# A change to a kernel

A Trainium2 kernel in raw Bass. Each change is traced through the code before it is run; then its result is given, and at the end why.

## The inputs

From the reference program:

~~~python
kernel_name = 'mk_adj_ffn_d4_adj_r2_01db31'
~~~

The reference program's inputs, by name, type and shape:

~~~text
x: float32 [2048, 128]
adj: int32 [2048, 2048]
L0_gnn_W: float32 [128, 128]
L0_gnn_a: float32 [256, 1]
L0_ffn_Wg: float32 [128, 8]
L0_ffn_bg: float32 [8]
L0_ffn_W1: float32 [8, 128, 256]
L0_ffn_b1: float32 [8, 256]
L0_ffn_W2: float32 [8, 256, 128]
L0_ffn_b2: float32 [8, 128]
L1_gnn_W: float32 [128, 128]
L1_gnn_a: float32 [256]
L1_ffn_W_in: float32 [128, 644]
L1_ffn_conv_w: float32 [384, 4]
L1_ffn_conv_b: float32 [384]
L1_ffn_dt_bias: float32 [4]
L1_ffn_A_log: float32 [4]
L1_ffn_D: float32 [4]
L1_ffn_norm_w: float32 [256]
L1_ffn_W_out: float32 [256, 128]
L1_ffn_W_lin: float32 [128, 128]
L1_ffn_b_lin: float32 [128]
L2_gnn_weight: float32 [256, 128]
L2_gnn_bias: float32 [128]
L2_ffn_Wg: float32 [8, 128]
L2_ffn_bg: float32 [8]
L2_ffn_W1: float32 [8, 512, 128]
L2_ffn_b1: float32 [8, 512]
L2_ffn_W2: float32 [8, 128, 512]
L2_ffn_b2: float32 [8, 128]
L3_gnn_W: float32 [128, 128]
L3_gnn_a: float32 [256, 1]
L3_gnn_wtrans: float32 [256, 128]
L3_ffn_W_fx: float32 [512, 128]
L3_ffn_b_fx: float32 [512]
L3_ffn_W_x: float32 [512, 128]
L3_ffn_b_x: float32 [512]
L3_ffn_W_slice: float32 [64, 64]
L3_ffn_b_slice: float32 [64]
L3_ffn_temperature: float32 [1, 8, 1, 1]
L3_ffn_hy_in_w: float32 [1168, 512]
L3_ffn_hy_conv_w: float32 [640, 3]
L3_ffn_hy_conv_b: float32 [640]
L3_ffn_hy_dt_bias: float32 [8]
L3_ffn_hy_A_log: float32 [8]
L3_ffn_hy_D: float32 [8]
L3_ffn_hy_fcD_w: float32 [8, 512]
L3_ffn_hy_norm_w: float32 [512]
L3_ffn_hy_out_w: float32 [512, 512]
L3_ffn_out_w: float32 [128, 512]
L3_ffn_out_b: float32 [128]
~~~

## The kernel

This version passes the check below. Parts that the changes do not touch are left out, as marked.

~~~python
from contextlib import ExitStack
import numpy as np
import concourse.bass as bass
from concourse import mybir
F32 = mybir.dt.float32
BF16 = mybir.dt.bfloat16
F32R = mybir.dt.float32r
I32 = mybir.dt.int32
ALU = mybir.AluOpType
ACT = mybir.ActivationFunctionType
AX = mybir.AxisListType
P = 128
N = 2048
D = 128
NT = N // P
NG = N // 512
# ... lines 17 to 20 left out
E = 8
# ... lines 22 to 31 left out
NS = 64
SH = 8
SG = 64
SI = 512
HYP = 2 * SI + 2 * NS + 2 * SH
STAGES = ["gnn0", "moe0", "gnn1", "mamba", "sage", "moe2", "gnn3", "slice"]
def program(nc, t, outs):
    with ExitStack() as ctx:
        def sb(name, shape, dt=F32):
            return ctx.enter_context(nc.sbuf_tensor(name, shape, dt))
# ... lines 42 to 48 left out
        def later(name, count):
            return reused[name][1] + count
        def S(name):
            name = reused.get(name, (name,))[0]
            if name not in sems:
                sems[name] = ctx.enter_context(nc.semaphore(name))
            return sems[name]
        x = sb("x", [P, NT, D])
        hT = sb("hT", [P, N])
        adjT = sb("adjT", [P, NT, N], BF16)
        ps = ctx.enter_context(nc.psum_tensor("ps", [P, 8, 512], F32))
        ident = sb("ident", [P, P])
        zeros = sb("zeros", [P, 256], BF16)
# ... lines 62 to 80 left out
        rowrec = sb("rowrec", [P, 2, 4])
# ... lines 82 to 88 left out
        big = sb("big", [P, 8 * N])
        scaled = big[:, 0:4096].rearrange("p (b n) -> p b n", b=AHEAD)
        PR = big[:, 4096:6144].rearrange("p (b n) -> p b n", b=SLOTS)
        att = big[:, 6144:7168].rearrange("p (b i d) -> p b i d", b=2, d=D)
        elu = big[:, 7168:8192].rearrange("p (b i d) -> p b i d", b=2, d=D)
        att_pos = big[:, 5 * N:5 * N + 1024].rearrange("p (b i d) -> p b i d", b=2, d=D)
# ... lines 95 to 100 left out
        expert_in = sb("expert_in", [P, 2048])
# ... lines 102 to 105 left out
        first = sb("first", [P, E])
        b1_T = {"L0": sb("b1_T0", [P, E * 2]), "L2": sb("b1_T2", [P, E * 4])}
        b2 = sb("b2", [E, 2, D])
        top = sb("top", [P, 8, NT, E])
# ... lines 110 to 141 left out
        after = sb("after", [P, P])
        ones = sb("ones", [P, P])
# ... lines 144 to 165 left out
        def in_adj(n, rows=P):
            a_o[0] += n
            assert a_o[0] <= NT * N // 2
            return adj_words[0:rows, a_o[0] - n:a_o[0]]
        wx_h = expert_in[0:NS, 0:SH * D].rearrange("p (h d) -> p h d", h=SH)
        o6 = SH * D
        ws_T, bx_T = expert_in[0:NS, o6:o6 + SG], expert_in[0:NS, o6 + SG:o6 + SG + SH]
        o6 += SG + SH
        bs_b, temp_b = expert_in[:, o6:o6 + SG], expert_in[:, o6 + SG:o6 + SG + SH]
# ... lines 175 to 179 left out
        hy_small = in_adj(4 * SH).rearrange("p (q h) -> p q h", q=4)
        hy_fcD = in_adj(4 * SH).rearrange("p (k h) -> p k h", k=4)
        hy_nw = in_adj(4)
# ... lines 183 to 190 stand in the diff
        st_T = in_adj(4 * SG).rearrange("p (k g) -> p k g", k=4)
        block_o = in_adj(4 * P).rearrange("p (k g) -> p k g", k=4)
        slice_w = in_adj(4 * D).rearrange("p (k d) -> p k d", k=4)
        hc_raw = in_adj(6 * 66).rearrange("p (q l) -> p q l", q=6)
# ... lines 195 to 198 left out
        hy_a = in_adj(SI, SG)
        hy_cbm = in_adj(2 * SG, SG).rearrange("p (s l) -> p s l", s=2)
        hy_dt = in_adj(6 * 2 * SH, SG).rearrange("p (q h) -> p q h", q=6)
# ... lines 202 to 222 stand in the diff
                return y_rows[:, i, :]
            return h_all[:, i, :] if n == 7 else h_ring[:, i % 8, :]
        def norm_stats(dve, n, c):
            if n == 0:
                dve.wait_ge(S(f"x_in{c}"), 16)
            else:
                dve.wait_ge(S("x_updates"), need[STAGES[n - 1]] + UPDATES[STAGES[n - 1]] // NG * (c + 1))
            for i in range(4 * c, 4 * c + 4):
                dve.bn_stats(stats[:, i, :], x[:, i, :]).then_inc(S("stats"), 1)
# ... lines 232 to 237 stand in the diff
            pool.tensor_scalar(std[:, tiles], mean_var[:, tiles, 1], EPS, None, ALU.add).then_inc(S("std"), 1)
            pool.wait_ge(S("std"), NG * n + c + 1)
            pool.tensor_tensor(rstd[:, tiles], std[:, tiles], power[:, :], ALU.pow).then_inc(S("rstd"), 1)
        def norm_std(act, n, c):
            tiles = slice(4 * c, 4 * c + 4)
            act.wait_ge(S("mean_var"), NT * n + 4 * (c + 1))
            act.activation(std[:, tiles], mean_var[:, tiles, 1], ACT.Sqrt, bias=EPS).then_inc(S("std"), 1)
        def norm_ring_free(eng, n, c):
            if c >= 2 and n != 4:
# ... lines 247 to 253 stand in the diff
            dve.scalar_tensor_tensor(shift[:, tiles], mean_var[:, tiles, 0], -1.0, rstd[:, tiles],
                                     ALU.mult, ALU.mult).then_inc(S("shift"), 1)
            norm_ring_free(dve, n, c)
            for i in range(4 * c, 4 * c + 2):
                dve.tensor_scalar(norm_row(n, i), x[:, i, :], mean_var[:, i, 0:1], rstd[:, i:i + 1],
                                  ALU.subtract, ALU.mult).then_inc(S("h_rows"), 1)
        def norm_scalar(act, n, c):
            act.wait_ge(S("shift"), NG * n + c + 1)
            norm_ring_free(act, n, c)
            for i in range(4 * c + 2, 4 * c + 4):
                act.activation(norm_row(n, i), x[:, i, :], ACT.Identity, bias=shift[:, i:i + 1],
                               scale=rstd[:, i:i + 1]).then_inc(S("h_rows_act"), 1)
        def warm(pe, bank, count):
            pe.wait_ge(S("zeros"), 1)
            for _ in range(count):
                pe.matmul(ps[:, bank, 0:256], zeros[:, 0:P], zeros[:, 0:256], start=True, stop=True)
        def norm_tensor(pe, n, c, bank):
            for i in range(4 * c, 4 * c + 4):
                if i < 4 * c + 2:
                    pe.wait_ge(S("h_rows"), 8 * n + 2 * c + i % 4 + 1)
                else:
                    pe.wait_ge(S("h_rows_act"), 8 * n + 2 * c + i % 4 - 1)
                pe.transpose(ps[:, bank, (i % 4) * P:(i % 4 + 1) * P], norm_row(n, i), ident[:, :])\
                    .then_inc(S("h_turned"), 1)
        def norm_turned(act, n, c, bank):
            act.wait_ge(S("h_turned"), NT * n + 4 * (c + 1))
            act.copy(hT[:, c * 512:(c + 1) * 512], ps[:, bank, :]).then_inc(S("hT"), 1)
        def hT_ready(eng, n, c=NG - 1):
            eng.wait_ge(S("hT"), NG * n + c + 1)
        GAT = {"L0": 0, "L1": 1, "L3": 2}
        VAL = {"L0": [0], "L1": [1], "L3": [2, 3]}
        SEG0 = {"L0": 0, "L1": NG, "L3": 2 * NG}
# ... lines 286 to 306 left out
        def gat_tensor(pe, L, n):
# ... lines 308 to 340 left out
            pe.transpose(ps[0:NT, 0, 0:P], scores[:, 1, :], ident[:, :]).then_inc(S("scores_turned"), 1)
            pe.wait_ge(S("extremes"), l + 1 if L != "L3" else 4)
# ... lines 343 to 346 left out
            def spread_rise(k, c, sign):
                pe.wait_ge(S("Rcol"), SEG0[L] // NG + sign + 1)
# ... lines 349 to 352 left out
                for i in range(4):
                    mm = pe.matmul(ps[:, 6 + k % 2, i * P:(i + 1) * P],
                                   Rcol[:, sign, 4 * c + i:4 * c + i + 1].to_broadcast([P, P]), ident[:, :],
                                   start=True, stop=True)
# ... lines 357 to 363 stand in the diff
                        pe.wait_ge(S("neg_kept"), NG)
                else:
                    pe.wait_ge(S("acc_read"), k - 1)
                b0 = 2 * (k % 2)
                for j in range(NT):
# ... lines 369 to 377 left out
                    for i in range(4):
                        mm = pe.matmul(ps[:, b0 + i // 2, i % 2 * VC:(i % 2 + 1) * VC],
# ... lines 380 to 392 stand in the diff
                act.wait_ge(S("values"), NG * l + c + 1)
                b0, w = value_banks(c), D + 2
                act.copy(scores[:, :, 4 * c:4 * c + 4].rearrange("p s (b k) -> p b k s", k=2),
# ... lines 396 to 414 left out
            for s in range(PASSES[L]):
                sign = -1.0 if s else 1.0
                act.wait_ge(S("rise_at"), SEG0[L] // NG + s + 1)
                act.activation(Rcol[:, s, :], rise_at[:, s, :], ACT.Exp, bias=0.0 if s else -SHIFT,
                               scale=sign * RISE).then_inc(S("Rcol"), 1)
                act.wait_ge(S("s2_rel"), SEG0[L] // NG + s + 1)
                act.activation(KF[:, s, :], s2_rel[:, s, :], ACT.Exp, bias=0.0 if s else SHIFT, scale=sign)\
# ... lines 422 to 432 stand in the diff
                    at = NT * k + j
                    if at >= AHEAD:
                        act.wait_ge(S("weights"), at - AHEAD + 1)
                    act.activation(scaled[:, j % AHEAD, :], ps[:, 6 + k % 2, :], ACT.Identity, bias=0.0,
# ... lines 437 to 443 stand in the diff
                            norm_scalar(act, n + 1, c - 1)
                    if j == 4 and (c >= 2 and sign == 0 and L != "L3" or c and sign == 1):
                        turned = c - 1 if sign else c - 2
# ... lines 447 to 462 stand in the diff
            if L == "L0":
# ... lines 464 to 471 left out
            dve.tensor_reduce(extremes[:, 0:1], ps[0:NT, 0, 0:P], AX.X, ALU.max).then_inc(S("extremes"), 1)
            if L == "L3":
                dve.tensor_reduce(extremes[:, 1:2], ps[0:NT, 0, 0:P], AX.X, ALU.min).then_inc(S("extremes"), 1)
# ... lines 475 to 489 left out
            def weigh(k, c, sign, j):
                at = NT * k + j
# ... lines 492 to 499 left out
            def attend(k, c, sign):
                dve.wait_ge(S("weights_used"), NT * (k + 1))
# ... lines 502 to 509 left out
                dve.tensor_tensor(by_pair(out[:, c % 2, :, :]), pair(b0, 0, D),
                                  rowrec[:, k % 2, :].rearrange("p (b k) -> p b k", k=2).unsqueeze(3)
                                  .to_broadcast([P, 2, 2, D]), ALU.mult).then_inc(S(name), 1)
                dve.sem_inc(S("acc_read"), 1)
                if L == "L3" and sign == 1:
# ... lines 515 to 550 stand in the diff
                            gate_sums(dve, 0, c - 2, 4 + c % 2)
                            hT_low(dve, 0, c - 2)
# ... lines 553 to 562 stand in the diff
            norm_vector(dve, n + 1, NG - 1)
            if L == "L0":
# ... lines 565 to 600 left out
        def moe_tensor(pe, L, n):
# ... lines 602 to 609 left out
            def up(jj, item, extra=0):
                i, s, c, k = item
                at = jj * per + (base + i + extra)
# ... lines 613 to 655 left out
            for i in range(per):
# ... lines 657 to 660 left out
                if (s, k) == (1, HC[L] - 1):
                    pe.wait_ge(S("comb8"), later("comb8", 16 * (m + 1)))
                    pe.matmul(ps[:, c, :], b2[:, m, :], comb8[:, c * 512:(c + 1) * 512], start=False, stop=False,
                              skip_group_check=True).then_inc(S("mixing"), 1)
# ... lines 665 to 669 left out
        def moe_scalar(act, L, n):
# ... lines 671 to 676 left out
            with act.Fori(0, E // 2) as jj:
                def high(i):
                    at = jj * per + (base + i)
# ... lines 680 to 682 left out
                for i, s, c, k in items:
                    at = jj * per + (base + i)
                    act.wait_ge(S("up"), at + 1)
                    act.wait_ge(S("h_lo"), at + 1)
                    act.sem_inc(S("seen"), 1)
# ... lines 688 to 698 left out
        def moe_vector(dve, L, n):
# ... lines 700 to 702 left out
            def step(ins):
# ... lines 704 to 779 left out
                    pool.sem_inc(S("seen"), 1)
# ... lines 781 to 821 left out
        NQ = len(PARTS)
# ... lines 823 to 851 left out
                    pe.sem_inc(S("seen"), 1)
# ... lines 853 to 983 left out
            def body(g, last):
                def copy_turned(i):
                    on_chunk(act, g, "m_yT_turned", i)
                    on_chunk(act, g, "m_out", i - 2)
                    act.copy(y_T[:, i % 2, :], ps[:, 3, 0:DI]).then_inc(S("m_yT"), 1)
                def tail(i):
                    on_chunk(act, g, "m_square", i - 1)
                    act.activation(y_square[:, :], y_gated[:, i % 2, :], ACT.Square,
                                   accum_out=sumsq[:, bass.ds(g * 4 + i, 1)]).then_inc(S("m_square"), 1)
                    on_chunk(act, g, "m_out", i)
                    act.copy(y_rows[:, bass.ds(g * 4 + i, 1), :], ps[:, 3, DI:DI + D]).then_inc(S("m_y_rows"), 1)
                for i in range(4):
                    if not (last and i == 3):
                        decays(g, i + 1)
                    if i >= 1:
                        copy_turned(i - 1)
                    if not last and i < NQ:
                        seed(g, i)
                    if not last and i >= 1:
                        tanh(g, i - 1)
                    if i >= 1:
                        tail(i - 1)
                if not last:
                    rows(g)
                if g:
                    norm_scalar(act, n + 1, g - 1)
                copy_turned(3)
                tail(3)
# ... lines 1012 to 1022 left out
            def body(g, last):
                for i in range(4):
                    on_chunk(pool, g, "m_rows", i)
                    on_chunk(pool, g, "m_y_parts", i - 2)
                    on_chunk(pool, g, "m_x_decayed", i - 2)
                    x3 = xb_rows[:, i, 0:DI].rearrange("p (h d) -> p h d", h=NH)
                    pool.tensor_tensor(x_dt[:, i % 2, :].rearrange("p (h d) -> p h d", h=NH), x3,
                                       heads(g, dts[:, 3, :], i, HD), ALU.mult).then_inc(S("m_x_dt"), 1)
                    on_chunk(pool, g, "m_y_skip", i - 2)
                    pool.tensor_tensor(x_skip[:, i % 2, :].rearrange("p (h d) -> p h d", h=NH), x3,
                                       small_in[:, 2, :].unsqueeze(2).to_broadcast([P, NH, HD]), ALU.mult)\
                        .then_inc(S("m_x_skip"), 1)
                    on_chunk(pool, g, "m_x_dt", i)
                    on_chunk(pool, g, "m_decay", i)
                    on_chunk(pool, g, "m_state_new", i - 2)
                    last_row = decay[:, i % 2, :].rearrange("p (h l) -> p h l", h=NH)[:, :, P - 1]
                    pool.tensor_tensor(x_decayed[:, i % 2, :].rearrange("p (h d) -> p h d", h=NH),
                                       x_dt[:, i % 2, :].rearrange("p (h d) -> p h d", h=NH),
                                       last_row.unsqueeze(2).to_broadcast([P, NH, HD]), ALU.mult)\
                        .then_inc(S("m_x_decayed"), 1)
                    if not (last and i >= 2):
                        tri_times(g, i + 2)
                    if i == 1 and g:
                        roots(g - 1)
                    if i == 3 and g:
                        norm_pool(pool, n + 1, g - 1)
# ... lines 1049 to 1062 left out
        def mamba_vector(dve, n):
# ... lines 1064 to 1136 left out
            def body(g, last):
# ... lines 1138 to 1268 left out
        def sage_vector(dve, n):
# ... lines 1270 to 1293 left out
            for i in range(NT):
                b, c, q = i % 2, i // 4, i % 4
                dve.wait_ge(S("g_sums"), i + 1)
                dve.reciprocal(sage_rec[:, b:b + 1], ps[:, b, 3 * D:PW]).then_inc(S("g_rec"), 1)
# ... lines 1298 to 1301 left out
                dve.scalar_tensor_tensor(x[:, i, :], sage_sum[:, b, :], sage_rec[:, b:b + 1],
                                         x[:, i, :], ALU.mult, ALU.add).then_inc(S("x_updates"), 1)
# ... lines 1304 to 1308 left out
                if q == 3:
                    norm_stats(dve, n + 1, c)
            gate_sums(dve, 1, NG - 2, 4 + NG % 2)
            hT_low(dve, 1, NG - 2)
# ... lines 1313 to 1320 stand in the diff
            "m_zd": NT, "m_z_tanh": NT, "m_z_gate": NT, "m_dt_raw": NT, "m_dt_bias": 2, "m_dt_abs": 1,
            "m_dt_exp": 1, "m_dt_ln": 1, "m_dA": 1, "m_cum": 1, "m_carry": 1, "m_y_a": NT, "m_state_aged": NT}
        signals = """
            y_A_min y_block y_cb y_cbm y_clear y_conv y_conv_in y_dec y_dec_cb y_dt y_dt_abs y_dt_in y_exp
            y_fD y_gT y_gT_w y_gated y_halved y_ln y_mix y_normed y_o y_q y_raw y_rms y_rows y_slice_w
            y_spans y_ss y_t y_tanh y_tap y_tdA y_turned y_y y_z y_z_in y_z_tanh""".split()
# ... lines 1327 to 1384 stand in the diff
            for k in range(4):
                mm = pe.matmul(ps[:, 6, k * P:(k + 1) * P], wfx_T[:, k * P:(k + 1) * P], A_T[:, k * P:(k + 1) * P],
                               start=True, stop=True)
# ... lines 1388 to 1394 stand in the diff
            mm.then_inc(S("y_dt_in"), 1)
            for q, w in HPARTS:
                c0 = SI + q * P if q < 4 else 2 * SI + (q - 4) * NS
# ... lines 1398 to 1405 left out
            pe.wait_ge(S("s_loaded"), later("s_loaded", S_LOADED))
            pe.matmul(ps[0:SG, 4, :], after[0:SG, 0:SG], hy_tdA[:, 0, :], start=True, stop=True)\
                .then_inc(S("y_spans"), 1)
            pe.matmul(ps[0:SG, 5, :], before[:, :], hy_tdA[:, 1, :], start=True, stop=True).then_inc(S("y_spans"), 1)
# ... lines 1410 to 1437 left out
            pe.wait_ge(S("y_block"), after_mamba("y_block", 3))
# ... lines 1439 to 1442 left out
            for c in range(NG):
                for i in range(4):
                    at = (4 * c + i) * P
                    for k in range(4):
                        mm = pe.matmul(ps[:, 4 + c, i * P:(i + 1) * P], sw_T[:, k, at:at + P], slice_w[:, k, :],
# ... lines 1448 to 1480 stand in the diff
            act.activation(hy_small[0:SG, 1, :], hy_small[0:SG, 1, :], ACT.Exp).then_inc(S("y_exp"), 1)
            act.wait_ge(S("y_exp"), after_mamba("y_exp", 2))
            act.activation(hy_dt[:, 3, :], hy_dt[:, 2, :], ACT.Ln, bias=1.0).then_inc(S("y_ln"), 1)
            act.wait_ge(S("y_conv_in"), after_mamba("y_conv_in", 1))
            act.wait_ge(S("y_clear"), after_mamba("y_clear", 2))
            act.copy(hc_raw[:, 0:4, 2:66], ps[:, 3, 0:256].rearrange("p (q l) -> p q l", q=4)).then_inc(S("y_raw"), 1)
# ... lines 1487 to 1490 left out
            act.activation(hc_tanh[0:NS, 4:6, :], hc[0:NS, 4:6, :], ACT.Tanh).then_inc(S("y_tanh"), 1)
            act.wait_ge(S("y_z_in"), after_mamba("y_z_in", 1))
            act.activation(hz, ps[0:SG, 0, :], ACT.Tanh, scale=0.5).then_inc(S("y_z_tanh"), 1)
            for s in range(2):
                act.wait_ge(S("y_spans"), after_mamba("y_spans", s + 1))
                act.activation(hy_dec[:, s, :], ps[0:SG, 4 + s, :], ACT.Exp).then_inc(S("y_dec"), 1)
            act.wait_ge(S("y_turned"), after_mamba("y_turned", 1))
            act.copy(hx_rows, ps[0:SG, 6, :]).then_inc(S("y_rows"), 1)
# ... lines 1499 to 1501 left out
            act.activation(hy_ss[:, 0:1], hy_ss[:, 0:1], ACT.Sqrt, scale=1.0 / SI, bias=EPS).then_inc(S("y_rms"), 1)
# ... lines 1503 to 1569 stand in the diff
            dve.tensor_scalar(hy_small[:, 1, :], hy_small[:, 1, :], 88.0, None, ALU.min).then_inc(S("y_A_min"), 1)
            dve.wait_ge(S("s_norm"), later("s_norm", 1))
            dve.tensor_scalar(sn_rec, ps[:, 5, :], 1e-5, None, ALU.add).then_inc(S("s_q"), 1)
# ... lines 1573 to 1579 stand in the diff
            for k in range(4):
                for s in range(2):
                    r = slice(s * 64, s * 64 + 64)
# ... lines 1583 to 1610 left out
            for k in (2, 0, 1):
                at = {2: 0, 0: 6, 1: 12}[k]
# ... lines 1613 to 1696 left out
        need = {}
        total = 0
        for s in STAGES:
            need[s] = total
            total += UPDATES[s]
        x_total = total
# ... lines 1703 to 1709 stand in the diff
                pool.sem_inc(S(name), n)
# ... lines 1711 to 1727 left out
        def _(sp):
# ... lines 1729 to 1757 left out
            for c in range(parts):
                sp.wait_ge(S("x_updates"), x_total - parts + c + 1)
                tiles = slice(c * NT // parts, (c + 1) * NT // parts)
# ... lines 1761 to 1777 left out
        def _(act):
            for s in STAGES:
# ... lines 1780 to 1787 left out
                if s == "slice":
                    slice_scalar(act, NORMS[s])
        @block.tensor
# ... lines 1791 to 1798 stand in the diff
                    moe_tensor(pe, "L" + s[3], NORMS[s])
# ... lines 1800 to 1822 left out
    for L in ("L0", "L2"):
# ... lines 1824 to 1871 left out
~~~

## The check

Each version is built for the chip and then run in the instruction-level simulator with its race detector on. The run must end, and the outputs must be finite and agree with the reference within bounds. A version can fail by a data race, a semaphore race, a deadlock, NaN or inf, wrong values, a read of memory that it has not written, or a refusal by the build. The simulator fills memory that was never written with NaN and refuses most reads of bytes that still belong to an earlier tile.

## Change 1, to the kernel above

~~~diff
--- before.py
+++ after.py
@@ -183,8 +183,8 @@
         hy_out = in_adj(4 * SI).rearrange("p (k n) -> p k n", k=4)
         wo_T = in_adj(4 * D).rearrange("p (k d) -> p k d", k=4)
         ob_b = in_adj(D)
-        logit_w = in_adj(SI)
-        logit_c = in_adj(SI)
+        logit_w = expert_in[:, 1168:1168 + SI]
+        logit_c = top[:, :, :, :].rearrange("p r i e -> p (r i e)")[:, 0:SI]
         A_T = in_adj(SI)
         q_rows = in_adj(SI)
         sn_rec = in_adj(SI)
@@ -202,21 +202,22 @@
         hy_fD = in_adj(SH, SG)
         hy_ss = in_adj(2, SG)
         sw_T = big[:, 0:4 * N].rearrange("p (k n) -> p k n", k=4)
-        o5 = 5 * N
+        o5 = 5 * N + 1024
         s_logit = big[:, o5:o5 + 1024].rearrange("p (b n) -> p b n", b=2)
-        s_exp = big[:, o5 + 1024:o5 + 2048].rearrange("p (b n) -> p b n", b=2)
-        s_sw = big[:, o5 + 2048:o5 + 3072].rearrange("p (b n) -> p b n", b=2)
-        s_acc = big[:, o5 + 3072:o5 + 3584]
-        s_hT = big[:, o5 + 3584:o5 + 4096].rearrange("p (i n) -> p i n", n=P)
-        s_h = big[:, o5 + 4096:o5 + 4608].rearrange("p (i d) -> p i d", d=D)
+        s_exp = big[:, o5 + 1024:o5 + 2560].rearrange("p (b n) -> p b n", b=3)
+        s_sw = big[:, o5 + 2560:o5 + 4096].rearrange("p (b n) -> p b n", b=3)
+        s_acc = big[:, o5 + 4096:o5 + 4608]
         h_all = big[:, 4 * N:5 * N].rearrange("p (i d) -> p i d", d=D)
         hz, hy_b, hy_mix = (Gf[0:SG, N + q * SI:N + (q + 1) * SI] for q in range(3))
-        hy_tdA, hy_dec = s_logit[0:SG], s_exp[0:SG]
+        hy_tdA, hy_dec = s_logit[0:SG], s_exp[0:SG, 0:2]
         s_max = sb("s_max", [P, 2, SH])
         s_sum = sb("s_sum", [P, 2, SH])
         s_rec = sb("s_rec", [P, 2, SH])
         before = sb("before", [SG, SG])
         low = sb("low", [SG, SG])
+        ones_bf = sb("ones_bf", [P, P], BF16)
+        c_rest = sb("c_rest", [P, SI])
+        c_parts = sb("c_parts", [P, SI], BF16)
         block = ctx.enter_context(nc.Block())
         def norm_row(n, i):
             if n == 4:
@@ -232,6 +233,8 @@
             for i in range(4 * c, 4 * c + 4):
                 dve.wait_ge(S("stats"), NT * n + i + 1)
                 dve.bn_aggr(mean_var[:, i, :], stats[:, i, :]).then_inc(S("mean_var"), 1)
+        def rooted_by_pool(n, c):
+            return n == 4 or n == 7 and c == NG - 1
         def norm_pool(pool, n, c):
             tiles = slice(4 * c, 4 * c + 4)
             pool.wait_ge(S("mean_var"), NT * n + 4 * (c + 1))
@@ -247,7 +250,7 @@
                 eng.wait_ge(S("h_turned"), NT * n + 4 * (c - 1))
         def norm_vector(dve, n, c):
             tiles = slice(4 * c, 4 * c + 4)
-            if n != 4:
+            if not rooted_by_pool(n, c):
                 dve.wait_ge(S("std"), NG * n + c + 1)
                 dve.reciprocal(rstd[:, tiles], std[:, tiles]).then_inc(S("rstd"), 1)
             dve.wait_ge(S("rstd"), NG * n + c + 1)
@@ -357,7 +360,10 @@
                 mm.then_inc(S("R"), 1)
             segments = gat_segments(L)
             spread_rise(*segments[0])
-            warm(pe, 0, 12)
+            if L == "L3":
+                slice_weights_tensor(pe)
+            else:
+                warm(pe, 0, 12)
             for k, c, sign in segments:
                 if k - SEG0[L] < 2:
                     if L == "L3":
@@ -380,13 +386,20 @@
                                        PR[:, j % SLOTS, i * P:(i + 1) * P], G[:, sign, j, :],
                                        start=(j == 0 and i % 2 == 0), stop=(j == NT - 1), skip_group_check=True)
                     mm.then_inc(S("weights_used"), 1)
+            if L == "L3":
+                return
             if L == "L0":
                 gates(pe, 0, n + 1, NG - 2, 4 + NG % 2)
                 pe.wait_ge(S("gate_sums"), NG - 2)
-            warm(pe, 4 + (NG - 1) % 2, 40 if L == "L3" else 30)
+            warm(pe, 4 + (NG - 1) % 2, 30)
             norm_tensor(pe, n + 1, NG - 1, 4 + (NG - 1) % 2)
             if L == "L0":
                 gates(pe, 0, n + 1, NG - 1, 4 + (NG - 1) % 2)
+        def exponential(act, L, c):
+            if L == "L1":
+                return
+            act.wait_ge(S("att"), {"L0": 0, "L3": 2 * NG}[L] + c + 1)
+            act.activation(elu[:, c % 2, :, :], att[:, c % 2, :, :], ACT.Exp).then_inc(S("elu"), 1)
         def gat_scalar(act, L, n):
             l = GAT[L]
             def keep(c):
@@ -422,11 +435,6 @@
                     .then_inc(S("KF"), 1)
                 act.activation(F[:, s, :], s2_rel[:, s, :], ACT.Exp, scale=sign * SLOPE).then_inc(S("F"), 1)
             act.wait_ge(S("KF"), SEG0[L] // NG + PASSES[L])
-            def exponential(c):
-                if L == "L1":
-                    return
-                act.wait_ge(S("att"), {"L0": 0, "L3": 2 * NG}[L] + c + 1)
-                act.activation(elu[:, c % 2, :, :], att[:, c % 2, :, :], ACT.Exp).then_inc(S("elu"), 1)
             for k, c, sign in gat_segments(L):
                 act.wait_ge(S("R"), k + 1)
                 for j in range(NT):
@@ -437,7 +445,7 @@
                                    scale=KF[:, sign, j:j + 1]).then_inc(S("scaled"), 1)
                     if c and sign == 0:
                         if j == 8:
-                            exponential(c - 1)
+                            exponential(act, L, c - 1)
                         if j == 13:
                             norm_std(act, n + 1, c - 1)
                         if j == 15:
@@ -447,16 +455,36 @@
                         norm_turned(act, n + 1, turned, 4 + turned % 2)
                         if L == "L0":
                             hT_high(act, n + 1, turned)
-            if L != "L3":
-                norm_turned(act, n + 1, NG - 2, 4 + (NG - 2) % 2)
+            if L == "L3":
+                return
+            norm_turned(act, n + 1, NG - 2, 4 + (NG - 2) % 2)
             if L == "L0":
                 hT_high(act, n + 1, NG - 2)
-            exponential(NG - 1)
+            exponential(act, L, NG - 1)
             norm_std(act, n + 1, NG - 1)
             norm_scalar(act, n + 1, NG - 1)
             norm_turned(act, n + 1, NG - 1, 4 + (NG - 1) % 2)
             if L == "L0":
                 hT_high(act, n + 1, NG - 1)
+        def add_rows(dve, L, c):
+            tiles = slice(4 * c, 4 * c + 4)
+            at = {"L0": 0, "L1": NG, "L3": 2 * NG}[L] + c + 1
+            dve.wait_ge(S("att"), at)
+            if L == "L1":
+                dve.tensor_tensor(x[:, tiles, :], x[:, tiles, :], att[:, c % 2, :, :], ALU.add)\
+                    .then_inc(S("x_updates"), 1)
+            else:
+                dve.scalar_tensor_tensor(x[:, tiles, :], att[:, c % 2, :, :], 0.0, x[:, tiles, :],
+                                         ALU.max, ALU.add).then_inc(S("elu_sum"), 1)
+        def add_negative(dve, L, c):
+            if L == "L1":
+                return
+            tiles = slice(4 * c, 4 * c + 4)
+            at = {"L0": 0, "L3": NG}[L] + c + 1
+            dve.wait_ge(S("elu"), at)
+            dve.wait_ge(S("elu_sum"), at)
+            dve.scalar_tensor_tensor(x[:, tiles, :], elu[:, c % 2, :, :], 1.0, x[:, tiles, :],
+                                     ALU.min, ALU.add).then_inc(S("x_updates"), 1)
         def gat_vector(dve, L, n):
             l = GAT[L]
             norm_stats(dve, n, 0)
@@ -515,36 +543,19 @@
                     dve.wait_ge(S("att_neg"), c + 1)
                     dve.tensor_tensor(att[:, c % 2, :, :], att_pos[:, c % 2, :, :], elu[:, c % 2, :, :], ALU.subtract)\
                         .then_inc(S("att"), 1)
-            def add_rows(c):
-                tiles = slice(4 * c, 4 * c + 4)
-                at = {"L0": 0, "L1": NG, "L3": 2 * NG}[L] + c + 1
-                dve.wait_ge(S("att"), at)
-                if L == "L1":
-                    dve.tensor_tensor(x[:, tiles, :], x[:, tiles, :], att[:, c % 2, :, :], ALU.add)\
-                        .then_inc(S("x_updates"), 1)
-                else:
-                    dve.scalar_tensor_tensor(x[:, tiles, :], att[:, c % 2, :, :], 0.0, x[:, tiles, :],
-                                             ALU.max, ALU.add).then_inc(S("elu_sum"), 1)
-            def add_negative(c):
-                if L == "L1":
-                    return
-                tiles = slice(4 * c, 4 * c + 4)
-                at = {"L0": 0, "L3": NG}[L] + c + 1
-                dve.wait_ge(S("elu"), at)
-                dve.wait_ge(S("elu_sum"), at)
-                dve.scalar_tensor_tensor(x[:, tiles, :], elu[:, c % 2, :, :], 1.0, x[:, tiles, :],
-                                         ALU.min, ALU.add).then_inc(S("x_updates"), 1)
             segments = gat_segments(L)
             for k, c, sign in segments:
                 for j in range(NT):
                     weigh(k, c, sign, j)
                     if j == 3 and k > SEG0[L]:
                         attend(*segments[k - 1 - SEG0[L]])
+                    if L == "L3" and k == SEG0[L] and j in (4, 7, 10):
+                        slice_weights_vector(dve, (j - 4) // 3)
                     if c and sign == 0:
                         if j == 4:
-                            add_rows(c - 1)
+                            add_rows(dve, L, c - 1)
                         if j == 6:
-                            add_negative(c - 1)
+                            add_negative(dve, L, c - 1)
                         if j == 7:
                             norm_stats(dve, n + 1, c - 1)
                         if j == 13 and L == "L0" and c >= 2:
@@ -553,10 +564,12 @@
                         if j == 11:
                             norm_vector(dve, n + 1, c - 1)
             attend(*segments[-1])
-            add_rows(NG - 1)
+            if L == "L3":
+                return
+            add_rows(dve, L, NG - 1)
             if L == "L0":
                 gate_sums(dve, 0, NG - 2, 4 + NG % 2)
-            add_negative(NG - 1)
+            add_negative(dve, L, NG - 1)
             norm_stats(dve, n + 1, NG - 1)
             if L == "L0":
                 hT_low(dve, 0, NG - 2)
@@ -1313,8 +1326,9 @@
             norm_vector(dve, n + 1, NG - 1)
             gate_sums(dve, 1, NG - 1, 4 + (NG - 1) % 2)
             hT_low(dve, 1, NG - 1)
-        def on_tile(eng, g, name, k):
-            eng.wait_ge(S(name), g * 4 + (k + 1 + 2))
+        def on_tile(eng, name, i):
+            if i >= 0:
+                eng.wait_ge(S(name), i + 1)
         last = {name: NT + 2 for name in CHUNKS} | {
             "m_conv_in": NQ * NG, "m_conv_raw": NQ * NG, "m_conv_seed": NQ * NG, "m_conv_tap": 9 * NG,
             "m_conv_tanh": NQ * NG, "m_conv": 4 * NG, "m_cb": NG, "m_cb_masked": NG, "m_halo": NQ * (NG - 1),
@@ -1327,58 +1341,55 @@
         reused.update({y: (m, last[m]) for y, m in zip(signals, sorted(last), strict=False)})
         def after_mamba(name, count):
             return reused[name][1] + count
-        TILES = ["s_logits", "s_add", "s_maxed", "s_sub", "s_exped", "s_summed", "s_rec", "s_sw", "s_acc", "s_A",
-                 "s_turned", "s_swT", "s_stagedT", "s_staged"]
+        LOGITS = [0, 1, 6, 7]
         S_LOADED = 16 * 15
         HPARTS = [(0, P), (1, P), (2, P), (3, P), (4, NS), (5, NS)]
         def heads8(ap, rows, w):
             return ap.unsqueeze(2).to_broadcast([rows, SH, w])
         def by_head(ap):
             return ap.rearrange("p (h g) -> p h g", h=SH)
-        def slice_weights_tensor(pe, before_x):
+        def slice_weights_tensor(pe):
             pe.wait_ge(S("logits_loaded"), later("logits_loaded", 16 * 5))
-            pe.wait_ge(S("zeros"), 1)
-            pe.wait_ge(S("x_updates"), before_x)
             for h in range(SH):
-                pe.matmul(ps[:, 0, h * SG:(h + 1) * SG], wx_h[:, h, :], ws_T, start=True, stop=True)
+                pe.matmul(ps[:, 4, h * SG:(h + 1) * SG], wx_h[:, h, :], ws_T, start=True, stop=True)
             for h in range(SH):
-                mm = pe.matmul(ps[:, 1, h * SG:(h + 1) * SG], bx_T[:, h:h + 1].to_broadcast([NS, P]), ws_T,
+                mm = pe.matmul(ps[:, 5, h * SG:(h + 1) * SG], bx_T[:, h:h + 1].to_broadcast([NS, P]), ws_T,
                                start=True, stop=True)
             mm.then_inc(S("s_weights"), 1)
-            for w in range(0, SI, 256):
-                mm = pe.matmul(ps[:, 2, w:w + 256], zeros[:, 0:P], zeros[:, 0:256], start=(w == 0), stop=False,
-                               skip_group_check=True)
-            mm.then_inc(S("s_cleared"), 1)
-        def slice_groups(eng, body):
-            with eng.Fori(0, NG - 1) as g:
-                body(g, False)
-            body(NG - 1, True)
         def slice_tensor(pe, n):
             pe.wait_ge(S("s_logit_w"), 2)
-            pe.wait_ge(S("s_cleared"), 1)
-            def logits(g, i):
-                on_tile(pe, g, "s_stagedT", i)
-                on_tile(pe, g, "s_add", i - 2)
-                pe.matmul(ps[:, i % 2, :], s_hT[:, i % 4, :], logit_w, start=True, stop=True)\
+            pe.wait_ge(S("s_c_parts"), 5)
+            def logits(i):
+                if i % 4 == 0:
+                    hT_ready(pe, n, i // 4)
+                on_tile(pe, "s_sub", i - 4)
+                pe.matmul(ps[:, LOGITS[i % 4], :], hT[:, i * P:(i + 1) * P], logit_w, start=True, stop=False)
+                pe.matmul(ps[:, LOGITS[i % 4], :], ones_bf[:, :], c_parts[:, :], start=False, stop=True)\
                     .then_inc(S("s_logits"), 1)
-            def body(g, last):
-                for i in range(4):
-                    if not (last and i >= 2):
-                        logits(g, i + 2)
-                    on_tile(pe, g, "s_sw", i)
-                    on_tile(pe, g, "s_staged", i)
-                    pe.matmul(ps[:, 2, :], s_h[:, i, :], s_sw[:, i % 2, :], start=False, stop=False,
-                              skip_group_check=True).then_inc(S("s_A"), 1)
-                    on_tile(pe, g, "s_swT", i - 2)
-                    for k in range(4):
-                        mm = pe.transpose(ps[:, 3 + i % 2, k * P:(k + 1) * P], s_sw[:, i % 2, k * P:(k + 1) * P],
-                                          ident[:, :])
-                    mm.then_inc(S("s_turned"), 1)
-            logits(0, 0)
-            logits(0, 1)
-            warm(pe, 3, 26)
-            slice_groups(pe, body)
-            pe.wait_ge(S("s_acc"), NT + 2)
+            pe.wait_ge(S("acc_read"), SEG0["L3"] + 2 * NG - 1)
+            for i in range(3):
+                logits(i)
+            hT_ready(pe, n, NG - 2)
+            for w in range(0, SI, 256):
+                pe.matmul(ps[:, 4, w:w + 256], zeros[:, 0:P], zeros[:, 0:256], start=(w == 0), stop=False,
+                          skip_group_check=True)
+            pe.wait_ge(S("acc_read"), SEG0["L3"] + 2 * NG)
+            warm(pe, 2, 26)
+            for i in range(NT):
+                if i == 5:
+                    norm_tensor(pe, n, NG - 1, 5)
+                if i + 3 < NT:
+                    logits(i + 3)
+                on_tile(pe, "s_sw", i)
+                pe.matmul(ps[:, 4, :], h_all[:, i, :], s_sw[:, i % 3, :], start=False, stop=False,
+                          skip_group_check=True).then_inc(S("s_A"), 1)
+                on_tile(pe, "s_swT", i - 2)
+                for k in range(4):
+                    mm = pe.transpose(ps[:, 2 + i % 2, k * P:(k + 1) * P], s_sw[:, i % 3, k * P:(k + 1) * P],
+                                      ident[:, :])
+                mm.then_inc(S("s_turned"), 1)
+            pe.wait_ge(S("s_acc"), NT - 1)
+            pe.wait_ge(S("s_zeroed"), 1)
             pe.matmul(ps[:, 5, :], ones[:, :], s_acc, start=True, stop=True).then_inc(S("s_norm"), 1)
             warm(pe, 6, 38)
             pe.wait_ge(S("s_AT"), later("s_AT", 1))
@@ -1388,7 +1399,7 @@
             mm.then_inc(S("s_st"), 1)
             warm(pe, 1, 18)
             pe.wait_ge(S("s_stT"), later("s_stT", 8))
-            pe.wait_ge(S("s_swT"), NT + 2)
+            pe.wait_ge(S("s_swT"), NT)
             for k in range(4):
                 mm = pe.matmul(ps[0:SG, 1, 0:2 * SH], st_T[:, k, :], hy_in[:, k, SI * 2 + 2 * NS:HYP],
                                start=(k == 0), stop=(k == 3))
@@ -1448,33 +1459,24 @@
                                        start=(k == 0), stop=(k == 3))
                 mm.then_inc(S("s_mixed"), 1)
         def slice_scalar(act, n):
-            def exps(g, i):
-                on_tile(act, g, "s_sub", i)
-                on_tile(act, g, "s_sw", i - 2)
-                act.activation(s_exp[:, i % 2, :], s_logit[:, i % 2, :], ACT.Exp).then_inc(S("s_exped"), 1)
-            def stage(g, i, first):
-                if not first:
-                    on_tile(act, g, "s_logits", i - 4)
-                    on_tile(act, g, "s_A", i - 4)
-                    act.sem_inc(S("seen"), 1)
-                act.copy(s_hT[:, i % 4, :], hT[:, bass.ds(g * 512 + i * P, P)]).then_inc(S("s_stagedT"), 1)
-                act.copy(s_h[:, i % 4, :], h_all[:, bass.ds(g * 4 + i, 1), :]).then_inc(S("s_staged"), 1)
-            hT_ready(act, n)
-            act.wait_ge(S("h_rows"), 8 * (n + 1))
-            act.wait_ge(S("h_rows_act"), 8 * (n + 1))
-            for i in range(4):
-                stage(0, i, True)
-            def body(g, last):
-                for i in range(4):
-                    if not (last and i == 3):
-                        exps(g, i + 1)
-                    on_tile(act, g, "s_turned", i)
-                    act.copy(sw_T[:, :, bass.ds(g * 512 + i * P, P)],
-                             ps[:, 3 + i % 2, :].rearrange("p (k n) -> p k n", k=4)).then_inc(S("s_swT"), 1)
-                    if not last:
-                        stage(g, i + 4, False)
-            exps(0, 0)
-            slice_groups(act, body)
+            def exps(i):
+                on_tile(act, "s_sub", i)
+                on_tile(act, "s_sw", i - 3)
+                act.activation(s_exp[:, i % 3, :], s_logit[:, i % 2, :], ACT.Exp).then_inc(S("s_exped"), 1)
+            exps(0)
+            exponential(act, "L3", NG - 1)
+            for i in range(NT):
+                if i + 1 < NT:
+                    exps(i + 1)
+                on_tile(act, "s_turned", i)
+                if i == 4:
+                    act.wait_ge(S("x_updates"), need["slice"])
+                act.copy(sw_T[:, :, i * P:(i + 1) * P],
+                         ps[:, 2 + i % 2, :].rearrange("p (k n) -> p k n", k=4)).then_inc(S("s_swT"), 1)
+                if i == 3:
+                    norm_scalar(act, n, NG - 1)
+                if i == 6:
+                    norm_turned(act, n, NG - 1, 5)
             act.wait_ge(S("y_dt_abs"), after_mamba("y_dt_abs", 1))
             act.activation(hy_dt[:, 2, :], hy_dt[:, 1, :], ACT.Exp, scale=-1.0).then_inc(S("y_exp"), 1)
             act.wait_ge(S("y_A_min"), after_mamba("y_A_min", 1))
@@ -1503,67 +1505,90 @@
             act.wait_ge(S("y_q"), after_mamba("y_q", 1))
             act.copy(slice_w.rearrange("p k d -> p (k d)"), ps[:, 2, :]).then_inc(S("y_slice_w"), 1)
         def slice_pool(pool, n):
-            with pool.Fori(0, NG) as g:
-                for i in range(4):
-                    b = i % 2
-                    on_tile(pool, g, "s_rec", i)
-                    on_tile(pool, g, "s_turned", i - 2)
-                    on_tile(pool, g, "s_acc", i - 2)
-                    pool.tensor_tensor(by_head(s_sw[:, b, :]), by_head(s_exp[:, b, :]), heads8(s_rec[:, b, :], P, SG),
-                                       ALU.mult).then_inc(S("s_sw"), 1)
-                    on_tile(pool, g, "s_sw", i)
-                    on_tile(pool, g, "s_acc", i - 1)
-                    pool.tensor_tensor(s_acc, s_acc, s_sw[:, b, :], ALU.add).then_inc(S("s_acc"), 1)
+            pool.wait_ge(S("weights_used"), NT * (SEG0["L3"] + 2 * NG))
+            pool.memset(block_o[:, :, :], 0.0).then_inc(S("y_block"), 1)
+            pool.memset(hc_raw[:, :, :], 0.0).then_inc(S("y_clear"), 1)
+            pool.memset(hy_mix, 0.0).then_inc(S("y_clear"), 1)
+            for i in range(NT):
+                if i == 3:
+                    norm_pool(pool, n, NG - 1)
+                on_tile(pool, "s_rec", i)
+                on_tile(pool, "s_turned", i - 3)
+                if i >= 3:
+                    pool.wait_ge(S("s_acc"), max(1, i - 3))
+                pool.tensor_tensor(by_head(s_sw[:, i % 3, :]), by_head(s_exp[:, i % 3, :]),
+                                   heads8(s_rec[:, i % 2, :], P, SG), ALU.mult).then_inc(S("s_sw"), 1)
+                if i:
+                    on_tile(pool, "s_sw", i)
+                    if i > 1:
+                        pool.wait_ge(S("s_acc"), i - 1)
+                    pool.tensor_tensor(s_acc, s_sw[:, 0, :] if i == 1 else s_acc, s_sw[:, i % 3, :], ALU.add)\
+                        .then_inc(S("s_acc"), 1)
             pool.wait_ge(S("s_loaded"), later("s_loaded", S_LOADED))
             pool.tensor_tensor(x[:, :, :], x[:, :, :], ob_b.unsqueeze(1).to_broadcast([P, NT, D]), ALU.add)\
                 .then_inc(S("s_x_bias"), 1)
+        def slice_weights_vector(dve, step):
+            if step == 0:
+                dve.wait_ge(S("logits_loaded"), later("logits_loaded", 16 * 5))
+                dve.tensor_scalar(temp_b, temp_b, 1e-6, None, ALU.max).then_inc(S("s_temp"), 1)
+                dve.memset(ones_bf[:, :], 1.0).then_inc(S("s_c_parts"), 1)
+                dve.memset(c_parts[:, :], 0.0).then_inc(S("s_c_parts"), 1)
+                dve.memset(ones[:, :], 1.0).then_inc(S("s_zeroed"), 1)
+                dve.wait_ge(S("s_temp"), later("s_temp", 1))
+                dve.reciprocal(temp_b, temp_b).then_inc(S("s_temp"), 1)
+            if step == 1:
+                dve.wait_ge(S("s_weights"), later("s_weights", 1))
+                dve.wait_ge(S("s_temp"), later("s_temp", 2))
+                dve.tensor_tensor(by_head(logit_w), by_head(ps[:, 4, :]), heads8(temp_b, P, SG), ALU.mult)\
+                    .then_inc(S("s_logit_w"), 1)
+                dve.tensor_tensor(by_head(logit_c), by_head(ps[:, 5, :]), bs_b.unsqueeze(1).to_broadcast([P, SH, SG]),
+                                  ALU.add).then_inc(S("s_bias_sum"), 1)
+            if step == 2:
+                dve.wait_ge(S("s_bias_sum"), 1)
+                dve.tensor_tensor(by_head(logit_c), by_head(logit_c), heads8(temp_b, P, SG), ALU.mult)\
+                    .then_inc(S("s_logit_w"), 1)
+                dve.wait_ge(S("s_logit_w"), 2)
+                dve.wait_ge(S("s_c_parts"), 2)
+                dve.tensor_copy(c_parts[0:1, :], logit_c[0:1, :]).then_inc(S("s_c_parts"), 1)
+                dve.wait_ge(S("s_c_parts"), 3)
+                dve.tensor_tensor(c_rest[0:1, :], logit_c[0:1, :], c_parts[0:1, :], ALU.subtract)\
+                    .then_inc(S("s_c_rest"), 1)
+                dve.wait_ge(S("s_c_rest"), 1)
+                dve.tensor_copy(c_parts[32:33, :], c_rest[0:1, :]).then_inc(S("s_c_parts"), 1)
+                dve.wait_ge(S("s_c_parts"), 4)
+                dve.tensor_tensor(c_parts[64:65, :], c_rest[0:1, :], c_parts[32:33, :], ALU.subtract)\
+                    .then_inc(S("s_c_parts"), 1)
         def slice_vector(dve, n):
-            dve.wait_ge(S("logits_loaded"), later("logits_loaded", 16 * 5))
-            dve.tensor_scalar(temp_b, temp_b, 1e-6, None, ALU.max).then_inc(S("s_temp"), 1)
-            dve.wait_ge(S("s_temp"), later("s_temp", 1))
-            dve.reciprocal(temp_b, temp_b).then_inc(S("s_temp"), 1)
-            dve.wait_ge(S("s_weights"), later("s_weights", 1))
-            dve.wait_ge(S("s_temp"), later("s_temp", 2))
-            dve.tensor_tensor(by_head(logit_w), by_head(ps[:, 0, :]), heads8(temp_b, P, SG), ALU.mult)\
-                .then_inc(S("s_logit_w"), 1)
-            dve.tensor_tensor(by_head(logit_c), by_head(ps[:, 1, :]), bs_b.unsqueeze(1).to_broadcast([P, SH, SG]),
-                              ALU.add).then_inc(S("s_bias_sum"), 1)
-            dve.wait_ge(S("s_bias_sum"), 1)
-            dve.tensor_tensor(by_head(logit_c), by_head(logit_c), heads8(temp_b, P, SG), ALU.mult)\
-                .then_inc(S("s_logit_w"), 1)
-            dve.memset(s_acc, 0.0).then_inc(S("s_zeroed"), 1)
-            dve.memset(ones[:, :], 1.0).then_inc(S("s_zeroed"), 1)
-            dve.memset(block_o[:, :, :], 0.0).then_inc(S("y_block"), 1)
-            dve.memset(hc_raw[:, :, :], 0.0).then_inc(S("y_clear"), 1)
-            dve.memset(hy_mix, 0.0).then_inc(S("y_clear"), 1)
-            dve.wait_ge(S("s_zeroed"), 2)
-            dve.wait_ge(S("s_logit_w"), 2)
-            def centred(g, i):
+            def centred(i):
                 b = i % 2
-                on_tile(dve, g, "s_logits", i)
-                on_tile(dve, g, "s_exped", i - 2)
-                dve.tensor_tensor(s_logit[:, b, :], ps[:, b, :], logit_c, ALU.add).then_inc(S("s_add"), 1)
-                on_tile(dve, g, "s_add", i)
-                on_tile(dve, g, "s_sub", i - 2)
-                dve.tensor_reduce(s_max[:, b, :], by_head(s_logit[:, b, :]), AX.X, ALU.max)\
+                on_tile(dve, "s_logits", i)
+                on_tile(dve, "s_sub", i - 2)
+                dve.tensor_reduce(s_max[:, b, :], by_head(ps[:, LOGITS[i % 4], :]), AX.X, ALU.max)\
                     .then_inc(S("s_maxed"), 1)
-                on_tile(dve, g, "s_maxed", i)
-                dve.tensor_tensor(by_head(s_logit[:, b, :]), by_head(s_logit[:, b, :]),
+                on_tile(dve, "s_maxed", i)
+                on_tile(dve, "s_exped", i - 2)
+                dve.tensor_tensor(by_head(s_logit[:, b, :]), by_head(ps[:, LOGITS[i % 4], :]),
                                   heads8(s_max[:, b, :], P, SG), ALU.subtract).then_inc(S("s_sub"), 1)
-            def body(g, last):
-                for i in range(4):
-                    b = i % 2
-                    if not (last and i == 3):
-                        centred(g, i + 1)
-                    on_tile(dve, g, "s_exped", i)
-                    on_tile(dve, g, "s_rec", i - 2)
-                    dve.tensor_reduce(s_sum[:, b, :], by_head(s_exp[:, b, :]), AX.X, ALU.add)\
-                        .then_inc(S("s_summed"), 1)
-                    on_tile(dve, g, "s_summed", i)
-                    on_tile(dve, g, "s_sw", i - 2)
-                    dve.reciprocal(s_rec[:, b, :], s_sum[:, b, :]).then_inc(S("s_rec"), 1)
-            centred(0, 0)
-            slice_groups(dve, body)
+            centred(0)
+            for i in range(NT):
+                if i == 0:
+                    add_rows(dve, "L3", NG - 1)
+                if i + 1 < NT:
+                    centred(i + 1)
+                b = i % 2
+                on_tile(dve, "s_exped", i)
+                on_tile(dve, "s_rec", i - 2)
+                dve.tensor_reduce(s_sum[:, b, :], by_head(s_exp[:, i % 3, :]), AX.X, ALU.add)\
+                    .then_inc(S("s_summed"), 1)
+                on_tile(dve, "s_summed", i)
+                on_tile(dve, "s_sw", i - 2)
+                dve.reciprocal(s_rec[:, b, :], s_sum[:, b, :]).then_inc(S("s_rec"), 1)
+                if i == 0:
+                    add_negative(dve, "L3", NG - 1)
+                if i == 1:
+                    norm_stats(dve, n, NG - 1)
+                if i == 3:
+                    norm_vector(dve, n, NG - 1)
             dve.wait_ge(S("s_loaded"), later("s_loaded", S_LOADED))
             dve.tensor_scalar(hy_cw, hy_cw, 0.5, None, ALU.mult).then_inc(S("y_halved"), 1)
             dve.tensor_scalar(hy_cb, hy_cb, 0.5, None, ALU.mult).then_inc(S("y_halved"), 1)
@@ -1573,7 +1598,7 @@
             dve.wait_ge(S("s_q"), later("s_q", 1))
             dve.reciprocal(sn_rec, sn_rec).then_inc(S("s_q"), 1)
             dve.wait_ge(S("s_q"), later("s_q", 2))
-            dve.tensor_tensor(A_T, ps[:, 2, :], sn_rec, ALU.mult).then_inc(S("s_AT"), 1)
+            dve.tensor_tensor(A_T, ps[:, 4, :], sn_rec, ALU.mult).then_inc(S("s_AT"), 1)
             dve.tensor_tensor(q_rows, ps[:, 5, :], sn_rec, ALU.mult).then_inc(S("s_q"), 1)
             dve.wait_ge(S("s_st"), later("s_st", 1))
             dve.wait_ge(S("s_q"), later("s_q", 3))
@@ -1703,7 +1728,6 @@
         CREDITS = {"act_h": RING, "h_lo": RING,
                    "down": RING, "comb_b0": 32}
         CREDITS |= {name: 2 for name in CHUNKS}
-        CREDITS |= {name: 2 for name in TILES}
         @block.gpsimd
         def _(pool):
             for name, n in CREDITS.items():
@@ -1791,8 +1815,6 @@
         def _(pe):
             gat_setup_tensor(pe)
             for s in STAGES:
-                if s == "slice":
-                    slice_weights_tensor(pe, need[s])
                 if s[:3] == "gnn":
                     gat_tensor(pe, "L" + s[3], NORMS[s])
                 if s[:3] == "moe":
~~~

### Trace

1. Hunks in order.
   - `logit_w` moves to `expert_in[:, 1168:1680]` and `logit_c` to the first 512 words of `top`.
   - The `big` carve moves `o5` to 11264, makes `s_exp` and `s_sw` triple, and drops `s_hT` and `s_h`. New tensors are `ones_bf`, `c_rest` and `c_parts`.
   - `rooted_by_pool` covers n == 7, c == 3. `norm_vector` uses it.
   - `gat_tensor` for L3 runs `slice_weights_tensor` (banks 4, 5) and returns before the tail. `exponential`, `add_rows` and `add_negative` move outward, and gat_scalar and gat_vector return early for L3.
   - `slice_weights_vector` runs at j = 4, 7, 10 of the first L3 segment.
   - `on_tile` loses its credits of 2, and `TILES` goes.
   - The slice loops are unrolled, with logits in banks 0, 1, 6, 7, the sum in bank 4, turns in 2 and 3, and the norm transpose in 5.
   - Pool takes over the three clears and starts `s_acc` from tiles 0 and 1.
   - `A_T` reads bank 4.

2. Sizes. o6 = 8·128 = 1024, then +64+8 = 1096, then +64+8 = 1168. So `logit_w` starts just past `temp_b` and ends at 1680, below 2048. `top` holds 8·16·8 = 1024 words, of which 512 are taken. In `big`: `s_logit` 11264..12288, `s_exp` ..13824, `s_sw` ..15360, `s_acc` 15360..15872, against 16384 words. `att_pos` is 10240..11264, exactly below. New tensors add 256 + 2048 + 1024 bytes per partition; the total cannot be formed from the printed lines.

3. First L3 segment. Does the bias path have its writers in order? Step 0 raises `s_c_parts` to 2 (`ones_bf`, then `c_parts` zeroed). Step 1 reads banks 4 and 5 after `s_weights`. Step 2 waits for `s_bias_sum` 1, scales `logit_c`, then waits `s_logit_w` 2 and `s_c_parts` 2. The copy to row 0 gives 3; the difference goes to `c_rest`; the copy to row 32 gives 4; the last subtract gives 5. PE waits `s_c_parts`, 5. All counts meet.

4. Are the values right? `ones_bf` times `c_parts` sums all 128 rows: row 0 high part, row 32 middle, row 64 low, the rest zero. That is three bf16 pieces of the bias, broadcast to each output row. `start=False` follows the `start=True` matmul on the same bank and full width, so it adds. Both operands of the second matmul are bf16, and those of the first are fp32. The arithmetic is sound.

5. Are the operands of each new DVE instruction legal? `dve.tensor_copy(c_parts[32:33, :], c_rest[0:1, :])` has one input, and starts at 32 and 0. `dve.tensor_tensor(c_rest[0:1, :], logit_c[0:1, :], c_parts[0:1, :], ALU.subtract)` has both inputs at partition 0. Then comes `dve.tensor_tensor(c_parts[64:65, :], c_rest[0:1, :], c_parts[32:33, :], ALU.subtract)`. Its in0 starts at partition 0 (quadrant 0) and in1 at partition 32 (quadrant 1). Both are SBUF tensors made by `sb(...)`. The Trainium skill's VectorE page says that the compiler back end compares the start partitions of the SBUF inputs of a `tensor_tensor` and refuses the instruction with NCC_IBIR297 when they differ. The same page describes such an instruction as one that can hang with a later Vector instruction. Here 0 and 32 differ, and neither operand is in PSUM. No branch avoids this line: step 2 is reached through `j in (4, 7, 10)` with (10 − 4)//3 = 2.

6. Does anything else go wrong at the seam? L3 segments are k = 8..15. The last has b0 = 2, so banks 2 and 3 are live. `logits(0..2)` use banks 0, 1, 6 after `acc_read` 15, which covers segment 14, the last user of 0 and 1. Bank 6 held R of k = 14, whose `scaled` reads precede that segment's `weights_used`. Bank 7 is first used by `logits(3)` after `acc_read` 16. Bank 4 is cleared after `hT_ready(pe, n, 2)`, so the turn of chunk 2 has been copied out.

7. Can the interleaved tail block? PE `logits(0)` leads to DVE `centred(0)`, to `exps(0)`, then ACT `exponential` waits for `att`. DVE's `att` comes from the last `attend`, before slice_vector. `add_rows` at i = 0 needs `att`, and `add_negative` after the first reciprocal needs `elu`, which needs only `exps(0)` and `att`. Stats follow at i = 1. Pool roots at its i = 3, needing `mean_var`, already queued. DVE `norm_vector` at i = 3 needs `rstd` after Pool tile 2. ACT `norm_scalar` at i = 3 follows `shift`. PE `norm_tensor` at i = 5 and ACT `norm_turned` at i = 6 feed `logits(12)`, issued at i = 9. No cycle appears.

8. Triple buffers. Pool writing slot i%3 waits `s_turned` i−2, i.e. tile i−3 turned, and `s_acc` max(1, i−3). `s_acc` count m means tile m added, so i−3 covers the read of tile i−3; for i = 3 the value 1 covers tile 0. Final `s_acc` is 15 = NT − 1. ACT's `s_exp` slot waits for `s_sw` of tile i−3, which itself depends on the `s_rec` of that tile. These hold.

9. Output overlap. `sw_T` k = 3 for i = 4..7 is 6656..7168, the `att` half of chunk 3. ACT waits `x_updates` at `need["slice"]` before i = 4. The `elu` half at 7680 is reached at i = 12, later still.

10. Weighing. The schedule, counts and overlays hold where printed; the loading of `expert_in` by sp is left out. The one firm fault is the subtract whose two SBUF inputs start at partitions 0 and 32. It is independent of timing and met while building, before any run. The forecast is a refusal by the build.

Verdict before the run: the build refuses it (chance of passing: 5 in 100).

### Result

The version failed with a data race.

~~~text
PsumBankConflict: PSUM bank conflict (core 0): PE WRITE(ps) and the earlier DVE READ(ps) both use PSUM bank 2, partitions 0-31, and nothing orders them: the earlier instruction is DVE instruction #1449 and engine PE is only synchronized with DVE instructions through #1448.
Prior Instruction I-3501 : DVE TensorTensor wait:S[rowrec]>=16 out=[dt.float32@big_set+7680:[[16384, 128], [1, 512]]] in=[dt.float32@ps_set+1024:[[4096, 128], [512, 2], [129, 2], [1, 128]], dt.float32@rowrec_set+4:[[8, 128], [1, 4], [0, 128]]] op=AluOpType.mult  update:S[att_neg]++1
Current Instruction I-9943 :  PE Matmult wait:S[zeros]>=1 out=[dt.float32@ps_set+1024:[[4096, 128], [1, 256]]] in=[dt.bfloat16@zeros_set:[[256, 128], [1, 256]], dt.bfloat16@zeros_set:[[256, 128], [1, 128]]] start_tensor_calc=True stop_tensor_calc=True tile_size=(128, 128) tile_position=(0, 0) 
~~~

## Trying a fix

The earlier instruction, DVE #1449, is the last `attend`: a TensorTensor that reads banks 2 and 3 and raises `att_neg`. The current one is PE's first matmul of `warm(pe, 2, 26)`. PE waited for `acc_read` 16, but `dve.sem_inc(S("acc_read"), 1)` is a separate instruction behind that read and does not mark its completion, so PE is ordered only through #1448. Inside the segments, later `weights` waits likely covered this; after segment 15 none follow. The new direct reuse of bank 2 exposed it. The repair must supply the read's own completion: `att_neg` rises once per chunk, so its fourth count, `NG`, is this read. It guards banks 2, 3 and 7 before any reuse. The earlier `acc_read` 15 wait is the same form, but segment 15's later weights follow that read.

~~~diff
--- before.py
+++ after.py
@@ -1374,5 +1374,5 @@
                 pe.matmul(ps[:, 4, w:w + 256], zeros[:, 0:P], zeros[:, 0:256], start=(w == 0), stop=False,
                           skip_group_check=True)
-            pe.wait_ge(S("acc_read"), SEG0["L3"] + 2 * NG)
+            pe.wait_ge(S("att_neg"), NG)
             warm(pe, 2, 26)
             for i in range(NT):
~~~

The fourth `att_neg` increment is attached to the TensorTensor that the message names, so the warm matmuls and the later turns in banks 2 and 3 come after its read. DVE issues it before `slice_vector` and needs nothing from the later PE work, so no cycle arises. The remaining risk is a fault hidden behind this early stop: the left-out semaphore reuse, the moved clears, or the long unrolled slice tail, none of which this run has fully tested. Chance of passing: 76 in 100.

The patched version passed the check.

The passing run confirms that the wait on the multiply's own increment orders PE behind the last read; it says nothing of timing, and the patched version was not run on a chip. The patch cures the fault and gives up no part of the change. That `weights` waits cover the `acc_read` 15 wait is a guess at left-out lines; that wait could also move to its multiply's own increment.

## Why change 1 failed

The message shows that PE's wait left this read unordered, and the Trainium skill's PSUM page gives the rule behind it: semaphore ops are sequencer-only and the sequencer waits only for dispatch, so an increment belongs on the producing instruction. Before the change, `pe.wait_ge(S("x_updates"), before_x)` stood ahead of PE's next use of the bank. That page says that a TensorE write meeting a VectorE read in one bank and quadrant raises `PSUM_COLLISION`, so a chip can be harmed too (not run).

The trace in hindsight. Step 6 went wrong. It took `acc_read` 15 as proof of finished reads of banks 0 and 1; that place is likely safe only through waits on later weights. It called banks 2 and 3 live, but for `acc_read` 16 it looked only at bank 7 and never asked what frees bank 2 before `warm(pe, 2, 26)`. Asking which instruction raises `acc_read` would have shown the gap.

Step 5 read the operands and the page correctly: partitions 0 and 32, and NCC_IBIR297 in the compiler back end. Step 10 went wrong twice: it repeated step 6's error in saying that the schedule holds, and it took that refusal as certain under this check, called the subtract the one firm fault, and forecast a refusal by the build. The patched version keeps that subtract and passes, so this check does not make that refusal. A chip hang was not run. By the page's model, a next Vector instruction writing SBUF from partition 0 would be held, because the last output started at partition 64. That likely closes it.

To carry over. When a change makes another engine rely on a semaphore before reusing a PSUM bank, find the instruction that raises it. A bare `sem_inc` after the reader does not prove the read is complete, so the wait must be on the increment attached to the reader, or on one that is ordered after the read's completion.
